# A change to a kernel

A Trainium2 kernel in Tile for eight cores. Each change is traced through the code before it is run; then its result is given, and at the end why.

## The inputs

From the reference program:

~~~python
kernel_name = 'mk_flamingo_gated_d1_seqx_r4_4ac406'
~~~

The reference program's inputs, by name, type and shape, before any split over the cores:

~~~text
x: bfloat16 [128, 128, 256]
ctx_1024: bfloat16 [128, 128, 256]
fside_Bx16xSxS2_0: bfloat16 [128, 16, 128, 128]
g_xattn: bfloat16 [1]
g_ffn: bfloat16 [1]
L0_xattn_Wq: bfloat16 [256, 256]
L0_xattn_bq: bfloat16 [256]
L0_xattn_Aq: bfloat16 [8, 256]
L0_xattn_Bq: bfloat16 [256, 8]
L0_xattn_Wk: bfloat16 [256, 256]
L0_xattn_bk: bfloat16 [256]
L0_xattn_Ak: bfloat16 [8, 256]
L0_xattn_Bk: bfloat16 [256, 8]
L0_xattn_Wv: bfloat16 [256, 256]
L0_xattn_bv: bfloat16 [256]
L0_xattn_Av: bfloat16 [8, 256]
L0_xattn_Bv: bfloat16 [256, 8]
L0_ffn_Wg: bfloat16 [256, 8]
L0_ffn_bg: bfloat16 [8]
L0_ffn_W1: bfloat16 [8, 256, 256]
L0_ffn_b1: bfloat16 [8, 256]
L0_ffn_W2: bfloat16 [8, 256, 256]
L0_ffn_b2: bfloat16 [8, 256]
~~~

## The kernel

This version passes the check below.

~~~python
from concourse import bass, mybir, masks
from concourse.libnrt import ArmIdentity
from concourse.kernels.custom_comms.operand import get_peer_info
from contextlib import ExitStack
F32, BF16, I32, U32 = mybir.dt.float32, mybir.dt.bfloat16, mybir.dt.int32, mybir.dt.uint32
ALU = mybir.AluOpType
ACTF = mybir.ActivationFunctionType
AX = mybir.AxisListType
ET = mybir.EngineType
NB = 16
GA, GB = 8, 6
GC = NB - GA - GB
EPS = 1e-5
BIG = 1e30
LO, HI = 1e-25, 1e25
SLOT = list(range(GA)) + [GA + GC + i for i in range(GB)] + [GA + i for i in range(GC)]
NF = 16
def input_shard_spec():
    return {}
def _chip_cores(n):
    return {ArmIdentity(k, n=n).logical: ArmIdentity(k, n=n).pa for k in range(n)}
def kernel(tc, ins, outs):
    nc = tc.nc
    ins = {k: v[tuple(slice(None) for _ in v.shape)] for k, v in ins.items()}
    x, ctx, bias = ins["x"], ins["ctx_1024"], ins["fside_Bx16xSxS2_0"]
    out = outs[0]
    cores = _chip_cores(128)
    with ExitStack() as st:
        pid = nc.sync.partition_id()
        const = st.enter_context(tc.tile_pool(name="const", bufs=1))
        acts = st.enter_context(tc.tile_pool(name="acts", bufs=1))
        io = st.enter_context(tc.tile_pool(name="io", bufs=3))
        bpool = st.enter_context(tc.tile_pool(name="bpool", bufs=4))
        wk = st.enter_context(tc.tile_pool(name="wk", bufs=2))
        ppool = st.enter_context(tc.tile_pool(name="ppool", bufs=2))
        sm = st.enter_context(tc.tile_pool(name="sm", bufs=2))
        psS = st.enter_context(tc.tile_pool(name="psS", bufs=1, space=bass.MemoryType.PSUM))
        psO = st.enter_context(tc.tile_pool(name="psO", bufs=1, space=bass.MemoryType.PSUM))
        psM = st.enter_context(tc.tile_pool(name="psM", bufs=3, space=bass.MemoryType.PSUM))
        dram = st.enter_context(tc.tile_pool(name="dram", bufs=1, space=bass.MemoryType.DRAM))
        x1 = acts.tile([128, NB, 256], F32, name="x1")
        rcpall = acts.tile([128, NB, 16], F32, name="rcpall")
        OW = NB * 256 + NF
        obuf = acts.tile([128, OW], BF16, name="obuf")
        recv = acts.tile([128, 7, OW], BF16, name="recv")
        st.enter_context(tc.manual_schedule())
        def load_xc(b0, n, dyn=None):
            s = bass.ds(pid * NB + b0, n) if dyn is None else bass.ds(dyn, n)
            xg = io.tile([128, 4, 256], BF16, name="xg", bufs=4)[:, 0:n, :]
            nc.sync.dma_start(out=xg, in_=x[s].rearrange("b q c -> q b c"))
            cg = io.tile([128, 4, 256], BF16, name="cg", bufs=2)[:, 0:n, :]
            nc.sync.dma_start(out=cg, in_=ctx[s].rearrange("b q c -> q b c"))
            return xg, cg
        def load_bias(b):
            bt = bpool.tile([128, 4, 512], BF16, name="bt")
            nc.sync.dma_start(out=bt[:], in_=bias[bass.ds(pid * NB + b, 1)].rearrange("o (r h) (q j) k -> (o h q) r (j k)", r=4, j=4))
            return bt
        warm = const.tile([128, 1], F32, name="warm")
        nc.vector.memset(warm[:], 0.0)
        nc.scalar.activation(warm[:], warm[:], ACTF.Exp)
        wl = {}
        for i, n in enumerate("kqv"):
            bb = recv[:, i, 1024:1040].rearrange("p (c r) -> p c r", c=2)
            a = recv[0:8, i, 512:768]
            if n != "v":
                nc.scalar.dma_start(out=bb, in_=ins[f"L0_xattn_B{n}"].rearrange("(c o) r -> o c r", c=2))
                nc.scalar.dma_start(out=a, in_=ins[f"L0_xattn_A{n}"][:, :])
            w = recv[:, i, 0:512].rearrange("p (c h) -> p c h", c=2)
            if n == "k":
                xcs = {0: load_xc(0, 4)}
            nc.sync.dma_start(out=w, in_=ins[f"L0_xattn_W{n}"].rearrange("(c o) h -> o c h", c=2))
            wl[n] = (w, a, bb)
        for key, t in (("B", wl["v"][2]), ("A", wl["v"][1])):
            nc.sync.dma_start(out=t, in_=ins["L0_xattn_Bv"].rearrange("(c o) r -> o c r", c=2) if key == "B" else ins["L0_xattn_Av"][:, :])
        bts = {0: load_bias(0)}
        xcs[1] = load_xc(4, 4)
        bts |= {b: load_bias(b) for b in (1, 2)}
        ident = const.tile([128, 128], BF16, name="ident")
        masks.make_identity(nc, ident[:])
        stage = const.tile([128, 128], BF16, name="stage")
        nc.vector.memset(stage[:], 0.0)
        pidx = const.tile([128, 1], I32, name="pidx")
        nc.gpsimd.iota(pidx[:], pattern=[[0, 1]], base=0, channel_multiplier=1)
        for i, n in enumerate("qk"):
            nc.gpsimd.dma_start(out=stage[2 * i:2 * i + 2, :].rearrange("c (r j) -> c r j", r=4),
                                in_=ins[f"L0_xattn_b{n}"].rearrange("(r c j) -> c r j", r=4, c=2))
        nc.gpsimd.dma_start(out=stage[4:20, :], in_=ins["L0_ffn_b1"].rearrange("e (c p) -> (e c) p", c=2))
        def row(name, n, key):
            t = const.tile([128, n], BF16, name=name)
            nc.gpsimd.dma_start(out=t[:], in_=ins[key].flatten().rearrange("(o n) -> o n", o=1).broadcast_to((128, n)))
            return t
        g2 = const.tile([128, 2], BF16, name="g2")
        for i, k in enumerate(("g_xattn", "g_ffn")):
            nc.gpsimd.dma_start(out=g2[:, i:i + 1], in_=ins[k].flatten().rearrange("(o n) -> o n", o=1).broadcast_to((128, 1)))
        bvrow = row("bvrow", 256, "L0_xattn_bv")
        pmask = const.tile([128, 2], F32, name="pmask")
        nc.vector.tensor_scalar(pidx[:], pidx[:], 4, 1, ALU.logical_shift_right, ALU.bitwise_and)
        nc.vector.tensor_copy(pmask[:, 1:2], pidx[:])
        nc.vector.tensor_scalar(pmask[:, 0:1], pmask[:, 1:2], -1.0, 1.0, ALU.mult, ALU.add)
        tg = const.tile([128, 2], F32, name="tg")
        wT = {}
        lora = {}
        def lora_b(n):
            i = "kqv".index(n)
            bb = wl[n][2]
            lora[n] = recv[0:8, i, 768:1024]
            bps = psM.tile([8, 256], BF16, name="pm")
            for c in range(2):
                nc.tensor.transpose(bps[:, c * 128:(c + 1) * 128], bb[:, c, :], ident[:])
            nc.scalar.activation(lora[n], bps[:], ACTF.Copy, scale=2.0)
        def weight(n):
            w, a, _ = wl[n]
            wt = const.tile([128, 2, 256], BF16, name=f"wt{n}")
            for hc in range(2):
                ps = psM.tile([128, 256], F32, name="pm")
                for oc in range(2):
                    nc.tensor.matmul(ps[:, oc * 128:(oc + 1) * 128], lhsT=w[:, oc, hc * 128:(hc + 1) * 128], rhs=ident[:],
                                     start=oc == 0, stop=False, skip_group_check=True)
                nc.tensor.matmul(ps[:], lhsT=a[:, hc * 128:(hc + 1) * 128], rhs=lora[n], start=False, stop=True, skip_group_check=True)
                if n == "v":
                    nc.scalar.activation(wt[:, hc, :], ps[:], ACTF.Copy, scale=tg[:, 0:1])
                else:
                    nc.scalar.activation(
                        wt[:, hc, :].rearrange("p (c r j) -> p c r j", c=2, r=4),
                        ps[:].rearrange("p (r c j) -> p c r j", r=4, c=2),
                        ACTF.Copy, scale=0.25 if n == "q" else 1.0)
            wT[n] = wt
        bcols = const.tile([128, 20], F32, name="bcols")
        def bias_columns():
            stp = psM.tile([128, 128], BF16, name="pm")
            nc.tensor.transpose(stp[:], stage[:], ident[:])
            nc.vector.tensor_copy(bcols[:], stp[:, 0:20])
            for c in range(2):
                nc.vector.tensor_scalar(bqm[:, 2 * c:2 * c + 2], pmask[:], bcols[:, c:c + 1], 0.25, ALU.mult, ALU.mult)
        bqm = const.tile([128, 4], F32, name="bqm")
        bcol = {"k": bcols[:, 2:4]}
        b1c = bcols[:, 4:20]
        bvt = const.tile([128, 256], F32, name="bvt")
        vaug = acts.tile([128, 8, 16, 17], BF16, name="vaug")
        nc.gpsimd.memset(vaug[:, :, :, 16:17], 1.0)
        ntA, ntB = GA + 7, GB + 7
        nc.vector.memset(obuf[:, NB * 256:OW], 0.0)
        nc.vector.memset(recv[:, :, NB * 256:OW], 0.0)
        def ob(b):
            return obuf[:, SLOT[b] * 256:SLOT[b] * 256 + 256]
        def norm_steps(srcs, dst, tag, eng, seng=None):
            n = len(srcs)
            mv = sm.tile([128, n, 2], F32, name=f"mv{tag}")
            w = sm.tile([128, n], F32, name=f"rw{tag}")
            y = sm.tile([128, n], F32, name=f"ry{tag}")
            t = sm.tile([128, n], F32, name=f"rt{tag}")
            s6 = sm.tile([128, n, 6], F32, name=f"s6{tag}")
            stats = [lambda i=i: nc.vector.bn_stats(s6[:, i, :], srcs[i]) for i in range(n)]
            stats += [lambda i=i: nc.vector.bn_aggr(mv[:, i, :], s6[:, i, :]) for i in range(n)]
            chain = [lambda: eng.tensor_scalar(w[:], mv[:, :, 1], EPS, None, ALU.add),
                     lambda: eng.tensor_scalar(y[:].bitcast(I32), w[:].bitcast(I32), -0.5, float(0x5F3759DF), ALU.mult, ALU.add),
                     lambda: eng.tensor_scalar(w[:], w[:], -0.5, None, ALU.mult)]
            for _ in range(2):
                chain += [lambda: eng.tensor_tensor(t[:], y[:], y[:], ALU.mult),
                          lambda: eng.tensor_tensor(t[:], t[:], w[:], ALU.mult)]
                if eng is nc.vector:
                    chain += [lambda: eng.scalar_tensor_tensor(y[:], t[:], 1.5, y[:], ALU.add, ALU.mult)]
                else:
                    chain += [lambda: eng.tensor_scalar(t[:], t[:], 1.5, None, ALU.add),
                              lambda: eng.tensor_tensor(y[:], t[:], y[:], ALU.mult)]
            scale = [lambda i=i: (seng or eng).tensor_scalar(dst[:, i, :], srcs[i], mv[:, i, 0:1], y[:, i:i + 1], ALU.subtract, ALU.mult)
                     for i in range(n)]
            return stats, chain, scale
        def run(*lists):
            for fs in lists:
                for f in fs:
                    f()
        def weave(chain, other):
            res, k = [], 0
            for i, f in enumerate(chain):
                res.append(f)
                k2 = (i + 1) * len(other) // len(chain)
                res += other[k:k2]
                k = k2
            return res + other[k:]
        def project(xc, n, va, eng, tag, split=False):
            xg, cg = xc
            N = n * 128
            xn = wk.tile([128, 4, 256], BF16, name="xn")[:, 0:n, :]
            xT = wk.tile([128, 2, 512], BF16, name="xT", bufs=1)[:, :, 0:N]
            cT = wk.tile([128, 2, 512], BF16, name="cT")[:, :, 0:N]
            kT = [wk.tile([128, 512], BF16, name=f"kT{c}")[:, 0:N] for c in range(2)]
            qbd = [wk.tile([128, 2, 512], BF16, name=f"qbd{c}")[:, :, 0:N] for c in range(2)]
            norm = norm_steps([xg[:, i, :] for i in range(n)], xn, tag, eng)
            def tr(src, dst):
                pt = psM.tile([128, 2, N], BF16, name="pm")
                for kc in range(2):
                    for i in range(n):
                        nc.tensor.transpose(pt[:, kc, i * 128:(i + 1) * 128], src[:, i, kc * 128:(kc + 1) * 128], ident[:])
                nc.vector.tensor_copy(dst, pt[:])
            def k(c):
                pk = psM.tile([128, N], F32, name="pm")
                for kc in range(2):
                    nc.tensor.matmul(pk[:], lhsT=wT["k"][:, kc, c * 128:(c + 1) * 128], rhs=cT[:, kc, :], start=kc == 0, stop=kc == 1)
                nc.scalar.activation(kT[c], pk[:], ACTF.Identity, bias=bcol["k"][:, c:c + 1])
            def q(c):
                pq = psM.tile([128, N], F32, name="pm")
                for kc in range(2):
                    nc.tensor.matmul(pq[:], lhsT=wT["q"][:, kc, c * 128:(c + 1) * 128], rhs=xT[:, kc, :], start=kc == 0, stop=kc == 1)
                for par in range(2):
                    if split and par == 1:
                        nc.vector.tensor_scalar(qbd[c][:, par, :], pq[:], pmask[:, par:par + 1], bqm[:, 2 * c + par:2 * c + par + 1], ALU.mult, ALU.add)
                    else:
                        nc.scalar.activation(qbd[c][:, par, :], pq[:], ACTF.Identity, bias=bqm[:, 2 * c + par:2 * c + par + 1], scale=pmask[:, par:par + 1])
            def v(i):
                m = min(2, n - i)
                pv = psM.tile([128, m, 256], F32, name="pm")
                for u in range(m):
                    for kc in range(2):
                        nc.tensor.matmul(pv[:, u, :], lhsT=cT[:, kc, (i + u) * 128:(i + u + 1) * 128], rhs=wT["v"][:, kc, :],
                                         start=u == 0 and kc == 0, stop=u == m - 1 and kc == 1, skip_group_check=True)
                nc.vector.tensor_tensor(
                    va[:, i:i + m, :, 0:16], pv[:].rearrange("p u (h d) -> p u h d", h=16),
                    bvt[:].rearrange("p (u h d) -> p u h d", u=1, h=16).broadcast_to((128, m, 16, 16)), ALU.add)
            return dict(res=(xg, kT, qbd), norm=norm, tr=[lambda: tr(cg, cT), lambda: tr(xn, xT)],
                        k=[lambda c=c: k(c) for c in range(2)], q=[lambda c=c: q(c) for c in range(2)],
                        v=[lambda i=i: v(i) for i in range(0, n, 2)])
        def scores(b, pr):
            xg, kT, qbd = pr
            i = b % 4
            bt = bts[b]
            S2 = [psS.tile([128, 2, 512], F32, name=f"S{i}") for i in range(2)]
            S = [S2[r // 2][:, r % 2, :] for r in range(4)]
            for c in range(2):
                for r in range(4):
                    nc.tensor.matmul(S[r][:, c * 256:(c + 1) * 256],
                                     lhsT=kT[c][32 * r:32 * r + 32, i * 128:(i + 1) * 128],
                                     rhs=qbd[c][32 * r:32 * r + 32, :, i * 128:(i + 1) * 128],
                                     start=c == 0, stop=False, skip_group_check=True)
            for r in range(4):
                sv = S[r].rearrange("k (p j) -> k p j", j=4)
                for j in range(4):
                    nc.tensor.matmul(sv[:, :, j], lhsT=bt[:, r, j * 128:(j + 1) * 128], rhs=ident[:],
                                     start=False, stop=j == 3, skip_group_check=True)
            P = ppool.tile([128, 4, 512], BF16, name="P")
            for i in range(2):
                nc.scalar.activation(P[:, 2 * i:2 * i + 2, :], S2[i][:], ACTF.Exp)
            return P
        def pv(P, va, rcp, xin, x1out):
            O = psO.tile([128, 16, 17], F32, name="O")
            for h in range(16):
                nc.tensor.matmul(O[:, h, :], lhsT=P[:, h // 4, (h % 4) * 128:(h % 4 + 1) * 128], rhs=va[:, h, :],
                                 start=h == 0, stop=h == 15, skip_group_check=True)
            nc.vector.reciprocal(rcp, O[:, :, 16])
            on = sm.tile([128, 16, 16], F32, name="on")
            nc.vector.tensor_tensor(on[:], O[:, :, 0:16], rcp.unsqueeze(2).broadcast_to((128, 16, 16)), ALU.mult)
            nc.gpsimd.tensor_tensor(x1out, on[:].rearrange("p h d -> p (h d)"), xin, ALU.add)
        def pre(x1s, x2, lg, eng=nc.vector):
            n = len(x1s)
            x2T = wk.tile([128, 2, 256], BF16, name="x2T")[:, :, 0:n * 128]
            norm = norm_steps(x1s, x2, f"f{n}", eng, nc.vector)
            def tr():
                pt = psM.tile([128, 2, n * 128], BF16, name="pm")
                for i in range(n):
                    for kc in range(2):
                        nc.tensor.transpose(pt[:, kc, i * 128:(i + 1) * 128], x2[:, i, kc * 128:(kc + 1) * 128], ident[:])
                nc.vector.tensor_copy(x2T, pt[:])
            def gate():
                L = psM.tile([128, n, 8], F32, name="pm")
                for i in range(n):
                    for kc in range(2):
                        nc.tensor.matmul(L[:, i, :], lhsT=x2T[:, kc, i * 128:(i + 1) * 128], rhs=wg[:, kc, :],
                                         start=i == 0 and kc == 0, stop=i == n - 1 and kc == 1, skip_group_check=True)
                nc.vector.tensor_tensor(lg, L[:], bgrow[:].unsqueeze(1).broadcast_to((128, n, 8)), ALU.add)
            return dict(x2T=x2T, norm=norm, tr=tr, gate=gate)
        def onehot(lg, n, oh):
            bl = lambda t: t.unsqueeze(2).broadcast_to((128, n, 8))
            mx = sm.tile([128, n], F32, name=f"mx{n}")
            eq = sm.tile([128, n, 8], F32, name=f"eq{n}")
            return [lambda: nc.vector.tensor_reduce(mx[:], lg, AX.X, ALU.max),
                    lambda: nc.vector.tensor_tensor(eq[:], lg, bl(mx[:]), ALU.is_equal),
                    lambda: nc.vector.tensor_tensor(eq[:], eq[:], desc[:].unsqueeze(1).broadcast_to((128, n, 8)), ALU.mult),
                    lambda: nc.vector.tensor_reduce(mx[:], eq[:], AX.X, ALU.max),
                    lambda: nc.vector.tensor_tensor(oh, eq[:], bl(mx[:]), ALU.is_equal)]
        def dispatch(g, lg, x2, nb):
            nt = nb + 7
            bc = lambda t: t.unsqueeze(1).broadcast_to((128, nb, 8))
            oh = sm.tile([128, nb, 8], BF16, name=f"oh{g}", bufs=1)
            pos = sm.tile([128, nb], U32, name=f"pos{g}", bufs=1)
            te = sm.tile([128, nt], I32, name=f"te{g}", bufs=1)
            t8 = [sm.tile([128, 8], F32, name=f"t8{i}{g}", bufs=1) for i in range(4)]
            cnt, incl, base, zero8 = t8
            ci = sm.tile([128, 8], I32, name=f"ci{g}", bufs=1)
            ps_ = sm.tile([128, nb, 8], F32, name=f"ps_{g}", bufs=1)
            posf = sm.tile([128, nb], F32, name=f"posf{g}", bufs=1)
            tj = sm.tile([128, nt, 8], F32, name=f"tj{g}", bufs=1)
            tef = sm.tile([128, nt], F32, name=f"tef{g}", bufs=1)
            C = []
            def count():
                C.append(psM.tile([128, nb + 1, 8], F32, name="pm"))
                nc.tensor.matmul(C[0][:, 0:nb, :], lhsT=trif[:], rhs=oh[:], start=True, stop=False, skip_group_check=True)
                for i in range(nb):
                    nc.tensor.matmul(C[0][:, i + 1:nb + 1, :], lhsT=ones[:], rhs=oh[:, i:i + 1, :].broadcast_to((128, nb - i, 8)),
                                     start=False, stop=i == nb - 1, skip_group_check=True)
            v = nc.vector
            where = [lambda: v.tensor_scalar(ci[:], C[0][:, nb, :], 127.0, None, ALU.add),
                     lambda: v.memset(zero8[:], 0.0),
                     lambda: v.tensor_scalar(ci[:], ci[:], 7, 7, ALU.logical_shift_right, ALU.logical_shift_left),
                     lambda: v.tensor_copy(cnt[:], ci[:]),
                     lambda: v.tensor_tensor_scan(incl[:], cnt[:], zero8[:], 0.0, ALU.add, ALU.add),
                     lambda: v.tensor_tensor(base[:], incl[:], cnt[:], ALU.subtract),
                     lambda: v.tensor_tensor(ps_[:], C[0][:, 0:nb, :], bc(base[:]), ALU.add),
                     lambda: v.tensor_tensor(ps_[:], ps_[:], oh[:], ALU.mult),
                     lambda: v.tensor_reduce(posf[:], ps_[:], AX.X, ALU.add),
                     lambda: v.tensor_copy(pos[:], posf[:]),
                     lambda: v.tensor_tensor(tj[:], jt[:, 0:nt].unsqueeze(2).broadcast_to((128, nt, 8)),
                                             incl[:].unsqueeze(1).broadcast_to((128, nt, 8)), ALU.is_ge),
                     lambda: v.tensor_reduce(tef[:], tj[:], AX.X, ALU.add),
                     lambda: v.tensor_scalar(te[:], tef[:], 7.0, None, ALU.min)]
            sc = []
            def scatter(i):
                d = nc.gpsimd.indirect_dma_start(
                    out=xsort[:], out_offset=bass.IndirectOffsetOnAxis(ap=pos[:, i:i + 1], axis=0),
                    in_=x2[:, i, :], in_offset=None)
                for p in sc:
                    tc.declare_no_dep(d.ins, p.ins, reason="positions are unique")
                sc.append(d)
            return dict(pos=pos, te=te, hot=onehot(lg[:], nb, oh[:]), count=count, where=where,
                        scatter=[lambda i=i: scatter(i) for i in range(nb)])
        def load_sorted(nt, t0=0, t1=None):
            xs = []
            for t in range(t0, t1 or nt, 8):
                n = min(8, nt - t)
                buf = bpool.tile([128, 4, 512], BF16, name="bt")[:].rearrange("p a (b c) -> p (a b) c", c=256)
                nc.sync.dma_start(out=buf[:, 0:n, :], in_=xsort[t * 128:(t + n) * 128, :].rearrange("(t p) c -> p t c", p=128))
                xs += [buf[:, i, :] for i in range(n)]
            return xs
        def tiles(g, nt, te, xs, hooks, eng):
            es, xsTs, hTs, ybuf, phs, late = [], {}, {}, [None], [None], []
            def tr(j):
                if j % 8 == 0:
                    _, vals = nc.values_load_multi_w_load_instructions(
                        te[0:1, j:min(j + 8, nt)], engines=[ET.PE, ET.Activation, ET.DVE], min_val=0, max_val=7,
                        skip_runtime_bounds_check_because="a sum of at most 8 comparisons, clamped to 7")
                    es.extend(vals)
                pt = psM.tile([128, 2, 128], BF16, name="pm")
                for kc in range(2):
                    nc.tensor.transpose(pt[:, kc, :], xs[j][:, kc * 128:(kc + 1) * 128], ident[:])
                xsTs[j] = sm.tile([128, 2, 128], BF16, name="xsT", bufs=4)
                nc.vector.tensor_copy(xsTs[j][:], pt[:])
            def mm1(j):
                e = es[j]
                if j % 2 == 0:
                    phs[0] = psS.tile([128, 2, 512], F32, name=f"S{j // 2 % 2}")
                ph = phs[0][:, j % 2, 0:256].rearrange("p (c t) -> p c t", c=2)
                for ic in range(2):
                    for kc in range(2):
                        nc.tensor.matmul(ph[:, ic, :], lhsT=w1[:, bass.ds(e, 1), kc, ic * 128:(ic + 1) * 128].rearrange("p o i -> p (o i)"),
                                         rhs=xsTs[j][:, kc, :], start=ic == 0 and kc == 0, stop=ic == 1 and kc == 1, skip_group_check=True)
                hTs[j] = sm.tile([128, 2, 128], BF16, name="hT", bufs=3)
                for ic in range(2):
                    nc.scalar.activation(hTs[j][:, ic, :], ph[:, ic, :], ACTF.Gelu, bias=b1c[:, bass.ds(e * 2 + ic, 1)])
            def mm2(j):
                e = es[j]
                py = psM.tile([128, 256], F32, name="pm")
                for ic in range(2):
                    nc.tensor.matmul(py[:], lhsT=hTs[j][:, ic, :], rhs=w2[:, bass.ds(e, 1), ic, :].rearrange("p o i -> p (o i)"), start=ic == 0, stop=ic == 1)
                if j % 8 == 0:
                    ybuf[0] = bpool.tile([128, 4, 512], BF16, name="bt")[:].rearrange("p a (b c) -> p (a b) c", c=256)
                nc.vector.scalar_tensor_tensor(ybuf[0][:, j % 8, :], py[:], tg[:, 1:2], b2t[:, bass.ds(e * 256, 256)], ALU.mult, ALU.add)
                if j % 4 == 3 or j == nt - 1:
                    t = j // 4 * 4
                    src = ybuf[0][:, t % 8:j % 8 + 1, :]
                    late.append(lambda: eng.dma_start(out=ysort[g][t * 128:(j + 1) * 128, :].rearrange("(t p) c -> p t c", p=128), in_=src))
            for j in range(nt + 3):
                if j < nt:
                    tr(j)
                if 0 <= j - 2 < nt:
                    mm1(j - 2)
                if late:
                    late.pop()()
                if 0 <= j - 3 < nt:
                    mm2(j - 3)
                for f in hooks.get(j, ()):
                    f()
            late.pop()()
        def gather(g, b0, nb, pos):
            yts = {}
            def get(i):
                yts[i] = sm.tile([128, 256], BF16, name="yt", bufs=8)
                nc.gpsimd.indirect_dma_start(
                    out=yts[i][:], out_offset=None, in_=ysort[g][:],
                    in_offset=bass.IndirectOffsetOnAxis(ap=pos[:, i:i + 1], axis=0))
            def add(i):
                nc.vector.tensor_tensor(ob(b0 + i), x1[:, b0 + i, :], yts[i][:], ALU.add)
            return [lambda i=i: get(i) for i in range(nb)], [lambda i=i: add(i) for i in range(nb)]
        def dense(lg, x2T, n, x1s, outs_):
            N = n * 128
            hot = onehot(lg, n, ohp[:, 0:n, 0:8])
            ohT = sm.tile([128, 256], BF16, name="ohT", bufs=1)[:, 0:N]
            ohm = sm.tile([128, 256], BF16, name="ohm", bufs=1)[:, 0:N]
            pyc = []
            def prep():
                pt = psM.tile([128, N], BF16, name="pm")
                for i in range(n):
                    nc.tensor.transpose(pt[:, i * 128:(i + 1) * 128], ohp[:, i, :], ident[:])
                nc.vector.tensor_copy(ohT, pt[:])
                nc.vector.tensor_scalar(ohm, pt[:], -1.0, None, ALU.add)
            hTs, phs = {}, [None]
            def mm1(e):
                if e % 2 == 0:
                    phs[0] = psS.tile([128, 2, 512], F32, name=f"S{e // 2 % 2}")
                ph = phs[0][:, e % 2, 0:2 * N].rearrange("p (c t) -> p c t", c=2)
                for ic in range(2):
                    for kc in range(2):
                        nc.tensor.matmul(ph[:, ic, :], lhsT=w1[:, e, kc, ic * 128:(ic + 1) * 128], rhs=x2T[:, kc, :],
                                         start=ic == 0 and kc == 0, stop=False, skip_group_check=True)
                    nc.tensor.matmul(ph[:, ic, :], lhsT=bsel[:, e, :], rhs=ohm, start=False, stop=ic == 1, skip_group_check=True)
                hTs[e] = sm.tile([128, 2, 256], BF16, name="hTd", bufs=3)[:, :, 0:N]
                for ic in range(2):
                    nc.scalar.activation(hTs[e][:, ic, :], ph[:, ic, :], ACTF.Gelu, bias=b1c[:, 2 * e + ic:2 * e + ic + 1])
            def mm2(e):
                for i in range(n):
                    for ic in range(2):
                        nc.tensor.matmul(pyc[0][:, i, :], lhsT=hTs[e][:, ic, i * 128:(i + 1) * 128], rhs=w2[:, e, ic, :],
                                         start=False, stop=e == 7 and i == n - 1 and ic == 1, skip_group_check=True)
            def start():
                pyc.append(psO.tile([128, n, 256], F32, name="O"))
                for i in range(n):
                    nc.tensor.matmul(pyc[0][:, i, :], lhsT=ohT[:, i * 128:(i + 1) * 128], rhs=b2p[:], start=i == 0, stop=False, skip_group_check=True)
            def main():
                mm1(0)
                start()
                for e in range(1, 10):
                    if e < 8:
                        mm1(e)
                    if e >= 2:
                        mm2(e - 2)
            def evac():
                for i in range(n):
                    nc.vector.scalar_tensor_tensor(outs_[i], pyc[0][:, i, :], tg[:, 1:2], x1s[i], ALU.mult, ALU.add)
            return hot, prep, main, evac
        span = {"A": (0, GA, 0), "C": (GA, GA + GC, 0), "B": (GA + GC, NB, NF)}
        first = {"A": 0, "B": GA, "C": GA + GB}
        def pieces(g, cuts):
            s0, s1, f = span[g]
            e = [0] + cuts + [s1 - s0]
            return [(s0 + i, s0 + j, slice((s0 + i) * 256, (s0 + j) * 256 + (f if s0 + j == s1 else 0))) for i, j in zip(e, e[1:])]
        out_r = out[:, :, :].rearrange("(r b) q c -> q r b c", r=8)
        def ship(g, part, sems, cc, enter=False):
            s0, s1, cs = part
            b0 = first[g] + s0 - span[g][0]
            cols = slice(s0 * 256, s1 * 256)
            for arm in tc.SwitchCoreId([ET.Pool, ET.SP], n=128):
                me = arm.logical % 8
                base = arm.logical - me
                if me != 0:
                    info = get_peer_info(arm.pa, cores[base])
                    cc.remote_dma(recv[:, me - 1, cs], obuf[:, cs], remote_sem=sems[me // 4],
                                  pid=info.peer_pid, routing_id=info.peer_routing_id, dma_engine_mask=info.peer_dma_mask)
                else:
                    if enter:
                        cc.wait_entry_barrier(synchronizes=[recv[:]])
                    nc.sync.dma_start(out=out_r[:, 0, b0:b0 + s1 - s0, :], in_=obuf[:, cols].rearrange("p (b c) -> p b c", c=256))
                    for sem, r0, r1 in ((sems[0], 1, 4), (sems[1], 4, 8)):
                        total = sum(bin(get_peer_info(cores[base + r], cores[base]).peer_dma_mask).count("1") for r in range(r0, r1))
                        cc.wait_inc(sem, total, acquire=[recv[:, r0 - 1:r1 - 1, cs]])
                        for r in range(r0, r1):
                            nc.sync.dma_start(out=out_r[:, r, b0:b0 + s1 - s0, :], in_=recv[:, r - 1, cols].rearrange("p (b c) -> p b c", c=256))
        x2g = {"A": wk.tile([128, GA, 256], BF16, name="x2A", bufs=1), "B": wk.tile([128, GB, 256], BF16, name="x2B", bufs=1),
               "C": wk.tile([128, GC, 256], BF16, name="x2C", bufs=1)}
        lgg = {"A": sm.tile([128, GA, 8], F32, name="lgA", bufs=1), "B": sm.tile([128, GB, 8], F32, name="lgB", bufs=1),
               "C": sm.tile([128, GC, 8], F32, name="lgC", bufs=1)}
        def group(b):
            return "A" if b < GA else "B" if b < GA + GB else "C"
        Ps, pres, proj = {}, {}, {}
        before = {b: [] for b in range(NB + 2)}
        behind = {b: [] for b in range(NB + 2)}
        late_pool = {b: [] for b in range(NB + 2)}
        late_dve = {b: [] for b in range(NB + 2)}
        def finish_pv(b):
            pv(Ps[b], vaug[:, b % 8], rcpall[:, b, :], proj[b // 4]["res"][0][:, b % 4, :], x1[:, b, :])
        def new_pre(p, eng=nc.vector):
            g = group(p)
            i = p - first[g]
            pres[p] = pre([x1[:, p, :], x1[:, p + 1, :]], x2g[g][:, i:i + 2, :], lgg[g][:, i:i + 2, :], eng)
            return pres[p]
        def step(b):
            if b + 3 < NB:
                bts[b + 3] = load_bias(b + 3)
            if b % 4 == 0 and b + 8 < NB:
                xcs[b // 4 + 2] = load_xc(b + 8, 4)
            s, pg = b % 4, b // 4 + 1
            other, chain, head, tail = [], [], [], []
            if pg < 4:
                p = proj[pg]
                behind[b] += (p["tr"], p["k"], p["q"][0:1] + p["v"][0:1], p["q"][1:] + p["v"][1:])[s] if pg > 1 or s > 1 else (p["tr"][0:1], p["tr"][1:] + p["k"])[s]
            if s == 1 and pg + 1 < 4:
                proj[pg + 1] = project(xcs[pg + 1], 4, vaug[:, 4 * ((pg + 1) % 2):4 * ((pg + 1) % 2) + 4], nc.gpsimd, "a")
            if s in (1, 2) and pg + 1 < 4:
                n = proj[pg + 1]["norm"]
                i = s - 1
                other += n[0][2 * i:2 * i + 2] + n[0][4 + 2 * i:6 + 2 * i]
                if i == 1:
                    late_pool[b] += n[1] + n[2][0:1]
                    late_pool[b + 1] += n[2][1:]
            if b % 2 == 1 and b >= 3:
                n = new_pre(b - 3)["norm"]
                head, chain, tail = n[0], n[1], n[2]
                behind[b].append(pres[b - 3]["tr"])
                behind[b + 1].insert(0, pres[b - 3]["gate"])
            Ps[b] = scores(b, proj[b // 4]["res"])
            if b == GA + 2:
                late_dve[b] += dA["hot"]
            if b == GA + 3:
                dA["count"]()
                other = weave(dA["where"], weave(chain, other) if chain else other)
                chain = []
                late_pool[b] += dA["scatter"][0:2]
                late_pool[b + 1] += dA["scatter"][2:5]
                late_pool[b + 2] += dA["scatter"][5:]
            run(head, weave(chain, other) if chain else other, tail, before[b])
            if b > 0:
                finish_pv(b - 1)
            run(behind[b], late_dve[b], late_pool[b])
        proj[0] = p0 = project(xcs[0], 4, vaug[:, 0:4], nc.vector, "a0", True)
        lora_b("k")
        run(p0["norm"][0], p0["tr"][0:1])
        weight("k")
        bias_columns()
        lora_b("q")
        run(p0["norm"][1], p0["norm"][2])
        weight("q")
        run(p0["k"], p0["tr"][1:], p0["q"])
        lora_b("v")
        nc.scalar.activation(tg[:], g2[:], ACTF.Tanh)
        weight("v")
        nc.vector.tensor_scalar(bvt[:], bvrow[:], tg[:, 0:1], None, ALU.mult)
        run(p0["v"])
        proj[1] = project(xcs[1], 4, vaug[:, 4:8], nc.vector, "a0")
        run(*proj[1]["norm"])
        ones = const.tile([128, 128], BF16, name="ones")
        nc.gpsimd.memset(ones[:], 1.0)
        trif = const.tile([128, 128], BF16, name="trif")
        nc.gpsimd.affine_select(trif[:], ones[:], pattern=[[1, 128]], base=0, channel_multiplier=-1,
                                compare_op=ALU.is_gt, fill=0.0)
        bgrow = row("bgrow", 8, "L0_ffn_bg")
        wg = const.tile([128, 2, 8], BF16, name="wg")
        nc.gpsimd.dma_start(out=wg[:], in_=ins["L0_ffn_Wg"].rearrange("(k p) e -> p k e", k=2))
        b2p = const.tile([128, 256], BF16, name="b2p")
        nc.vector.memset(b2p[:], 0.0)
        nc.gpsimd.dma_start(out=b2p[0:8, :], in_=ins["L0_ffn_b2"][:, :])
        b2t = const.tile([128, 2048], BF16, name="b2t")
        w1 = const.tile([128, 8, 2, 256], BF16, name="w1")
        w2 = const.tile([128, 8, 2, 256], BF16, name="w2")
        xsort = dram.tile([ntA * 128, 256], BF16, name="xsort")
        ysort = {"A": dram.tile([ntA * 128, 256], BF16, name="ysortA"), "B": dram.tile([ntB * 128, 256], BF16, name="ysortB")}
        zt = const.tile([128, 256], BF16, name="zt")
        nc.vector.memset(zt[:], 0.0)
        desc = const.tile([128, 8], F32, name="desc")
        for e in range(8):
            nc.vector.memset(desc[:, e:e + 1], float(8 - e))
        jt = const.tile([128, 16], F32, name="jt")
        ji = const.tile([128, 16], I32, name="ji")
        nc.gpsimd.iota(ji[:], pattern=[[128, 16]], base=0, channel_multiplier=0)
        nc.vector.tensor_copy(jt[:], ji[:])
        bsel = const.tile([128, 8, 128], BF16, name="bsel")
        nc.gpsimd.memset(bsel[:], BIG)
        nc.gpsimd.affine_select(bsel[:], bsel[:], pattern=[[-1, 8], [0, 128]], base=0, channel_multiplier=1,
                                compare_op=ALU.is_equal, fill=0.0)
        ohp = const.tile([128, 2, 128], BF16, name="ohp")
        nc.vector.memset(ohp[:], 0.0)
        dA = dispatch("A", lgg["A"], x2g["A"], GA)
        dB = dispatch("B", lgg["B"], x2g["B"], GB)
        with tc.collective(replica_groups=[list(range(8))], shared_outs=[recv[:]], sems=14) as cc:
            sems = [cc.sems[i:i + 2] for i in range(0, 14, 2)]
            for b in range(NB):
                if b == 3:
                    nc.sync.dma_start(out=b2t[:], in_=ins["L0_ffn_b2"].flatten().rearrange("(o n) -> o n", o=1).broadcast_to((128, 2048)))
                if b == 7:
                    before[b].append(lambda: nc.vector.tensor_scalar(b2t[:], b2t[:], tg[:, 1:2], None, ALU.mult))
                if b in (4, 5):
                    h = ntA // 2 if b == 4 else ntA - ntA // 2
                    r0 = 0 if b == 4 else ntA // 2
                    nc.sync.dma_start(out=xsort[r0 * 128:(r0 + h) * 128, :].rearrange("(t p) c -> p t c", p=128),
                                      in_=zt[:].rearrange("p (t c) -> p t c", t=1).broadcast_to((128, h, 256)))
                if 8 <= b < 12:
                    w, n = ((w1, "1"), (w2, "2"))[(b - 8) // 2]
                    h = 4 * (b % 2)
                    nc.sync.dma_start(out=w[:, h:h + 4], in_=ins[f"L0_ffn_W{n}"][h:h + 4].rearrange("e (k p) i -> p e k i", k=2))
                if b == 15:
                    xsA = load_sorted(ntA)
                step(b)
            def flag():
                ok = sm.tile([128, NB * 16], BF16, name="okt", bufs=1)
                rv = rcpall[:].rearrange("p b h -> p (b h)")
                nc.vector.tensor_scalar(ok[:], rv, LO, None, ALU.is_ge)
                nc.vector.scalar_tensor_tensor(ok[:], rv, HI, ok[:], ALU.is_le, ALU.mult)
                okm = sm.tile([128, 1], F32, name="okm", bufs=1)
                nc.vector.tensor_reduce(okm[:], ok[:], AX.X, ALU.min)
                nc.vector.tensor_scalar(obuf[:, NB * 256:NB * 256 + 1], okm[:], -1.0, 1.0, ALU.mult, ALU.add)
            xsB = []
            nC = new_pre(14, nc.gpsimd)
            w, cC = dB["where"], nC["norm"][1]
            hotC, prepC, mainC, evacC = dense(lgg["C"][:], nC["x2T"], GC, [x1[:, GA + GB + i, :] for i in range(GC)], [ob(GA + GB + i) for i in range(GC)])
            tiles("A", ntA, dA["te"], xsA, {
                0: [lambda: finish_pv(15)] + behind[16], 1: dB["hot"][0:2], 2: dB["hot"][2:], 3: [dB["count"]], 4: w[0:4], 5: w[4:7],
                6: w[7:10] + dB["scatter"], 7: w[10:], 8: nC["norm"][0] + cC, 13: nC["norm"][2] + [lambda: xsB.extend(load_sorted(ntB, 0, 8))],
                14: [nC["tr"]], 15: [nC["gate"]], 16: hotC[0:2], 17: hotC[2:]}, nc.sync)
            xsB += load_sorted(ntB, 8)
            prepC()
            gA, aA = gather("A", 0, GA, dA["pos"])
            pA, pB, (pC,) = pieces("A", [2, 5]), pieces("B", [2, 4]), pieces("C", [])
            run(gA)
            hooks = {5 + i: [f] for i, f in enumerate(aA)}
            hooks[6].append(lambda: ship("A", pA[0], sems[0], cc, True))
            hooks[9].append(lambda: ship("A", pA[1], sems[1], cc))
            hooks[12].append(lambda: ship("A", pA[2], sems[2], cc))
            hooks.setdefault(14, []).append(flag)
            tiles("B", ntB, dB["te"], xsB, hooks, nc.gpsimd)
            gB, aB = gather("B", GA, GB, dB["pos"])
            run(gB)
            mainC()
            for i in range(3):
                run(aB[2 * i:2 * i + 2])
                ship("B", pB[i], sems[3 + i], cc)
            evacC()
            fl = sm.tile([128, 1], F32, name="fl", bufs=1)
            nc.vector.tensor_reduce(fl[:], recv[:, :, NB * 256:NB * 256 + 1].rearrange("p r o -> p (r o)"), AX.X, ALU.max)
            flb = sm.tile([128, 1], BF16, name="flb", bufs=1)
            nc.vector.tensor_tensor(flb[:], fl[:], obuf[:, NB * 256:NB * 256 + 1], ALU.max)
            fp = psM.tile([128, 1], F32, name="pm")
            nc.tensor.matmul(fp[:], lhsT=ones[:], rhs=flb[:], start=True, stop=True)
            fi = sm.tile([128, 1], I32, name="fi", bufs=1)
            nc.vector.tensor_copy(fi[:], fp[:])
            ship("C", pC, sems[6], cc)
        bad = nc.values_load(fi[0:1, 0:1], min_val=0, max_val=128)
        with tc.If(bad > 0):
            with tc.For_i(0, 128) as b:
                xc = load_xc(0, 1, dyn=b)
                bn = recv[:, 0, 0:2048].rearrange("p (h k) -> p h k", h=16)
                nc.sync.dma_start(out=bn, in_=bias[bass.ds(b, 1)].rearrange("o h q k -> (o q) h k"))
                p = project(xc, 1, vaug[:, 0:1], nc.vector, "a1")
                xg, kT, qbd = p["res"]
                run(*p["norm"], p["tr"], p["k"], p["q"], p["v"])
                Sb = x1[:, 2:10, :].rearrange("p b c -> p (b c)").rearrange("p (h k) -> p h k", h=16)
                for r in range(4):
                    S = psS.tile([128, 2, 512], F32, name=f"S{r % 2}")[:, 0, :].rearrange("p (h k) -> p h k", h=4)
                    for c in range(2):
                        for par in range(2):
                            nc.tensor.matmul(S[:, 2 * c + par, :], lhsT=qbd[c][32 * r:32 * r + 32, par, :],
                                             rhs=kT[c][32 * r:32 * r + 32, :], start=c == 0 and par == 0, stop=c == 1 and par == 1,
                                             skip_group_check=True)
                    nc.vector.tensor_tensor(Sb[:, 4 * r:4 * r + 4, :], S, bn[:, 4 * r:4 * r + 4, :], ALU.add)
                m = sm.tile([128, 16], F32, name="fbm", bufs=1)
                nc.vector.tensor_reduce(m[:], Sb, AX.X, ALU.max)
                nc.vector.tensor_tensor(Sb, Sb, m[:].unsqueeze(2).broadcast_to((128, 16, 128)), ALU.subtract)
                Pq = recv[:, 1, 0:2048].rearrange("p (h k) -> p h k", h=16)
                nc.scalar.activation(Pq, Sb, ACTF.Exp)
                P = ppool.tile([128, 4, 512], BF16, name="P")
                for r in range(4):
                    pt = psM.tile([128, 512], BF16, name="pm")
                    for h in range(4):
                        nc.tensor.transpose(pt[:, h * 128:(h + 1) * 128], Pq[:, 4 * r + h, :], ident[:])
                    nc.vector.tensor_copy(P[:, r, :], pt[:])
                pv(P, vaug[:, 0], rcpall[:, 0, :], xg[:, 0, :], x1[:, 0, :])
                x2f = wk.tile([128, 1, 256], BF16, name="x2f", bufs=1)
                lgf = sm.tile([128, 1, 8], F32, name="lgf", bufs=1)
                p = pre([x1[:, 0, :]], x2f[:], lgf[:])
                run(*p["norm"], [p["tr"], p["gate"]])
                of = sm.tile([128, 256], BF16, name="of", bufs=1)
                hot, prep, main, evac = dense(lgf[:], p["x2T"], 1, [x1[:, 0, :]], [of[:]])
                run(hot, [prep, main, evac])
                nc.sync.dma_start(out=out[bass.ds(b, 1)].rearrange("o q c -> (o q) c"), in_=of[:])
~~~

## The check

Each version is built for the chip and then run in the instruction-level simulator with its race detector on. The run must end, and the outputs must be finite and agree with the reference within bounds. A version can fail by a data race, a semaphore race, a deadlock, NaN or inf, wrong values, a read of memory that it has not written, or a refusal by the build. The simulator fills memory that was never written with NaN and refuses most reads of bytes that still belong to an earlier tile. Tile gives a tile its slot at its first write; tiles of one tag take their slots in the order in which the code first writes them, while other ready work may be reordered; a deadlock over slots is found when the kernel is built. The race detector takes semaphore waits and drains, with what follows from them, as order. Queue order serves between TensorE's matmuls and transposes, except in the row-tile case below; on another engine it does not order a compute instruction's write after an earlier compute instruction's read, whatever the distance. It also counts as data races, when nothing orders them, two engines on one PSUM bank and 32-partition quadrant, reads included; two matmuls from different row tiles of one tiling mode into one bank and quadrant; and two Pool instructions in which different Q7 cores both read or both write the same 16 partitions, the cores being counted from each operand's start partition. A wait on an engine's compute instruction covers its earlier compute instructions. Most reads of SBUF or PSUM bytes last written under another tensor's name are refused, padding included.

## Change 1, to the kernel above

~~~diff
--- before.py
+++ after.py
@@ -60,12 +60,13 @@
         nc.scalar.activation(warm[:], warm[:], ACTF.Exp)
         wl = {}
         for i, n in enumerate("kqv"):
-            bb = recv[:, i, 1024:1040].rearrange("p (c r) -> p c r", c=2)
-            a = recv[0:8, i, 512:768]
+            room = obuf if n == "v" else recv[:, i, :]
+            bb = room[:, 1024:1040].rearrange("p (c r) -> p c r", c=2)
+            a = room[0:8, 512:768]
             if n != "v":
                 nc.scalar.dma_start(out=bb, in_=ins[f"L0_xattn_B{n}"].rearrange("(c o) r -> o c r", c=2))
                 nc.scalar.dma_start(out=a, in_=ins[f"L0_xattn_A{n}"][:, :])
-            w = recv[:, i, 0:512].rearrange("p (c h) -> p c h", c=2)
+            w = room[:, 0:512].rearrange("p (c h) -> p c h", c=2)
             if n == "k":
                 xcs = {0: load_xc(0, 4)}
             nc.sync.dma_start(out=w, in_=ins[f"L0_xattn_W{n}"].rearrange("(c o) h -> o c h", c=2))
@@ -101,9 +102,8 @@
         wT = {}
         lora = {}
         def lora_b(n):
-            i = "kqv".index(n)
             bb = wl[n][2]
-            lora[n] = recv[0:8, i, 768:1024]
+            lora[n] = (obuf if n == "v" else recv[:, "kqv".index(n), :])[0:8, 768:1024]
             bps = psM.tile([8, 256], BF16, name="pm")
             for c in range(2):
                 nc.tensor.transpose(bps[:, c * 128:(c + 1) * 128], bb[:, c, :], ident[:])
@@ -178,7 +178,7 @@
                 res += other[k:k2]
                 k = k2
             return res + other[k:]
-        def project(xc, n, va, eng, tag, split=False):
+        def project(xc, n, va, eng, tag, seng=None):
             xg, cg = xc
             N = n * 128
             xn = wk.tile([128, 4, 256], BF16, name="xn")[:, 0:n, :]
@@ -186,27 +186,29 @@
             cT = wk.tile([128, 2, 512], BF16, name="cT")[:, :, 0:N]
             kT = [wk.tile([128, 512], BF16, name=f"kT{c}")[:, 0:N] for c in range(2)]
             qbd = [wk.tile([128, 2, 512], BF16, name=f"qbd{c}")[:, :, 0:N] for c in range(2)]
-            norm = norm_steps([xg[:, i, :] for i in range(n)], xn, tag, eng)
-            def tr(src, dst):
-                pt = psM.tile([128, 2, N], BF16, name="pm")
+            norm = norm_steps([xg[:, i, :] for i in range(n)], xn, tag, eng, seng)
+            def tr(src, dst, i0=0, i1=n):
+                M = (i1 - i0) * 128
+                pt = psM.tile([128, 2, M], BF16, name="pm")
                 for kc in range(2):
-                    for i in range(n):
-                        nc.tensor.transpose(pt[:, kc, i * 128:(i + 1) * 128], src[:, i, kc * 128:(kc + 1) * 128], ident[:])
-                nc.vector.tensor_copy(dst, pt[:])
+                    for i in range(i0, i1):
+                        nc.tensor.transpose(pt[:, kc, (i - i0) * 128:(i - i0 + 1) * 128], src[:, i, kc * 128:(kc + 1) * 128], ident[:])
+                nc.vector.tensor_copy(dst[:, :, i0 * 128:i1 * 128], pt[:])
             def k(c):
                 pk = psM.tile([128, N], F32, name="pm")
                 for kc in range(2):
                     nc.tensor.matmul(pk[:], lhsT=wT["k"][:, kc, c * 128:(c + 1) * 128], rhs=cT[:, kc, :], start=kc == 0, stop=kc == 1)
                 nc.scalar.activation(kT[c], pk[:], ACTF.Identity, bias=bcol["k"][:, c:c + 1])
-            def q(c):
-                pq = psM.tile([128, N], F32, name="pm")
+            def q(c, i0=0, i1=n, split=False):
+                cols = slice(i0 * 128, i1 * 128)
+                pq = psM.tile([128, (i1 - i0) * 128], F32, name="pm")
                 for kc in range(2):
-                    nc.tensor.matmul(pq[:], lhsT=wT["q"][:, kc, c * 128:(c + 1) * 128], rhs=xT[:, kc, :], start=kc == 0, stop=kc == 1)
+                    nc.tensor.matmul(pq[:], lhsT=wT["q"][:, kc, c * 128:(c + 1) * 128], rhs=xT[:, kc, cols], start=kc == 0, stop=kc == 1)
                 for par in range(2):
                     if split and par == 1:
-                        nc.vector.tensor_scalar(qbd[c][:, par, :], pq[:], pmask[:, par:par + 1], bqm[:, 2 * c + par:2 * c + par + 1], ALU.mult, ALU.add)
+                        nc.vector.tensor_scalar(qbd[c][:, par, cols], pq[:], pmask[:, par:par + 1], bqm[:, 2 * c + par:2 * c + par + 1], ALU.mult, ALU.add)
                     else:
-                        nc.scalar.activation(qbd[c][:, par, :], pq[:], ACTF.Identity, bias=bqm[:, 2 * c + par:2 * c + par + 1], scale=pmask[:, par:par + 1])
+                        nc.scalar.activation(qbd[c][:, par, cols], pq[:], ACTF.Identity, bias=bqm[:, 2 * c + par:2 * c + par + 1], scale=pmask[:, par:par + 1])
             def v(i):
                 m = min(2, n - i)
                 pv = psM.tile([128, m, 256], F32, name="pm")
@@ -217,7 +219,7 @@
                 nc.vector.tensor_tensor(
                     va[:, i:i + m, :, 0:16], pv[:].rearrange("p u (h d) -> p u h d", h=16),
                     bvt[:].rearrange("p (u h d) -> p u h d", u=1, h=16).broadcast_to((128, m, 16, 16)), ALU.add)
-            return dict(res=(xg, kT, qbd), norm=norm, tr=[lambda: tr(cg, cT), lambda: tr(xn, xT)],
+            return dict(res=(xg, kT, qbd), norm=norm, trx=lambda *r: tr(xn, xT, *r), qr=q, tr=[lambda: tr(cg, cT), lambda: tr(xn, xT)],
                         k=[lambda c=c: k(c) for c in range(2)], q=[lambda c=c: q(c) for c in range(2)],
                         v=[lambda i=i: v(i) for i in range(0, n, 2)])
         def scores(b, pr):
@@ -518,58 +520,64 @@
             if b > 0:
                 finish_pv(b - 1)
             run(behind[b], late_dve[b], late_pool[b])
-        proj[0] = p0 = project(xcs[0], 4, vaug[:, 0:4], nc.vector, "a0", True)
+        proj[0] = p0 = project(xcs[0], 4, vaug[:, 0:4], nc.vector, "a0")
         lora_b("k")
-        run(p0["norm"][0], p0["tr"][0:1])
+        run(*p0["norm"], p0["tr"][0:1])
         weight("k")
         bias_columns()
         lora_b("q")
-        run(p0["norm"][1], p0["norm"][2])
         weight("q")
-        run(p0["k"], p0["tr"][1:], p0["q"])
-        lora_b("v")
-        nc.scalar.activation(tg[:], g2[:], ACTF.Tanh)
-        weight("v")
-        nc.vector.tensor_scalar(bvt[:], bvrow[:], tg[:, 0:1], None, ALU.mult)
-        run(p0["v"])
-        proj[1] = project(xcs[1], 4, vaug[:, 4:8], nc.vector, "a0")
-        run(*proj[1]["norm"])
-        ones = const.tile([128, 128], BF16, name="ones")
-        nc.gpsimd.memset(ones[:], 1.0)
-        trif = const.tile([128, 128], BF16, name="trif")
-        nc.gpsimd.affine_select(trif[:], ones[:], pattern=[[1, 128]], base=0, channel_multiplier=-1,
-                                compare_op=ALU.is_gt, fill=0.0)
-        bgrow = row("bgrow", 8, "L0_ffn_bg")
-        wg = const.tile([128, 2, 8], BF16, name="wg")
-        nc.gpsimd.dma_start(out=wg[:], in_=ins["L0_ffn_Wg"].rearrange("(k p) e -> p k e", k=2))
-        b2p = const.tile([128, 256], BF16, name="b2p")
-        nc.vector.memset(b2p[:], 0.0)
-        nc.gpsimd.dma_start(out=b2p[0:8, :], in_=ins["L0_ffn_b2"][:, :])
-        b2t = const.tile([128, 2048], BF16, name="b2t")
-        w1 = const.tile([128, 8, 2, 256], BF16, name="w1")
-        w2 = const.tile([128, 8, 2, 256], BF16, name="w2")
-        xsort = dram.tile([ntA * 128, 256], BF16, name="xsort")
-        ysort = {"A": dram.tile([ntA * 128, 256], BF16, name="ysortA"), "B": dram.tile([ntB * 128, 256], BF16, name="ysortB")}
-        zt = const.tile([128, 256], BF16, name="zt")
-        nc.vector.memset(zt[:], 0.0)
-        desc = const.tile([128, 8], F32, name="desc")
-        for e in range(8):
-            nc.vector.memset(desc[:, e:e + 1], float(8 - e))
-        jt = const.tile([128, 16], F32, name="jt")
-        ji = const.tile([128, 16], I32, name="ji")
-        nc.gpsimd.iota(ji[:], pattern=[[128, 16]], base=0, channel_multiplier=0)
-        nc.vector.tensor_copy(jt[:], ji[:])
-        bsel = const.tile([128, 8, 128], BF16, name="bsel")
-        nc.gpsimd.memset(bsel[:], BIG)
-        nc.gpsimd.affine_select(bsel[:], bsel[:], pattern=[[-1, 8], [0, 128]], base=0, channel_multiplier=1,
-                                compare_op=ALU.is_equal, fill=0.0)
-        ohp = const.tile([128, 2, 128], BF16, name="ohp")
-        nc.vector.memset(ohp[:], 0.0)
+        p0["trx"](0, 1)
+        run(p0["k"])
+        for c in range(2):
+            p0["qr"](c, 0, 1, True)
+        def first_v():
+            lora_b("v")
+            nc.scalar.activation(tg[:], g2[:], ACTF.Tanh)
+            weight("v")
+            nc.vector.tensor_scalar(bvt[:], bvrow[:], tg[:, 0:1], None, ALU.mult)
+        behind[0] += [lambda: p0["trx"](1, 4), lambda: p0["qr"](0, 1, 4, True), lambda: p0["qr"](1, 1, 4, True), first_v] + p0["v"]
+        proj[1] = project(xcs[1], 4, vaug[:, 4:8], nc.gpsimd, "a0", nc.vector)
+        late_dve[0] += proj[1]["norm"][0]
+        late_pool[0] += proj[1]["norm"][1]
+        before[1] += proj[1]["norm"][2]
         dA = dispatch("A", lgg["A"], x2g["A"], GA)
         dB = dispatch("B", lgg["B"], x2g["B"], GB)
         with tc.collective(replica_groups=[list(range(8))], shared_outs=[recv[:]], sems=14) as cc:
             sems = [cc.sems[i:i + 2] for i in range(0, 14, 2)]
             for b in range(NB):
+                if b == 2:
+                    ones = const.tile([128, 128], BF16, name="ones")
+                    nc.gpsimd.memset(ones[:], 1.0)
+                    trif = const.tile([128, 128], BF16, name="trif")
+                    nc.gpsimd.affine_select(trif[:], ones[:], pattern=[[1, 128]], base=0, channel_multiplier=-1,
+                                            compare_op=ALU.is_gt, fill=0.0)
+                    bgrow = row("bgrow", 8, "L0_ffn_bg")
+                    wg = const.tile([128, 2, 8], BF16, name="wg")
+                    nc.gpsimd.dma_start(out=wg[:], in_=ins["L0_ffn_Wg"].rearrange("(k p) e -> p k e", k=2))
+                    b2p = const.tile([128, 256], BF16, name="b2p")
+                    nc.vector.memset(b2p[:], 0.0)
+                    nc.gpsimd.dma_start(out=b2p[0:8, :], in_=ins["L0_ffn_b2"][:, :])
+                    b2t = const.tile([128, 2048], BF16, name="b2t")
+                    w1 = const.tile([128, 8, 2, 256], BF16, name="w1")
+                    w2 = const.tile([128, 8, 2, 256], BF16, name="w2")
+                    xsort = dram.tile([ntA * 128, 256], BF16, name="xsort")
+                    ysort = {"A": dram.tile([ntA * 128, 256], BF16, name="ysortA"), "B": dram.tile([ntB * 128, 256], BF16, name="ysortB")}
+                    zt = const.tile([128, 256], BF16, name="zt")
+                    nc.vector.memset(zt[:], 0.0)
+                    desc = const.tile([128, 8], F32, name="desc")
+                    for e in range(8):
+                        nc.vector.memset(desc[:, e:e + 1], float(8 - e))
+                    jt = const.tile([128, 16], F32, name="jt")
+                    ji = const.tile([128, 16], I32, name="ji")
+                    nc.gpsimd.iota(ji[:], pattern=[[128, 16]], base=0, channel_multiplier=0)
+                    nc.vector.tensor_copy(jt[:], ji[:])
+                    bsel = const.tile([128, 8, 128], BF16, name="bsel")
+                    nc.gpsimd.memset(bsel[:], BIG)
+                    nc.gpsimd.affine_select(bsel[:], bsel[:], pattern=[[-1, 8], [0, 128]], base=0, channel_multiplier=1,
+                                            compare_op=ALU.is_equal, fill=0.0)
+                    ohp = const.tile([128, 2, 128], BF16, name="ohp")
+                    nc.vector.memset(ohp[:], 0.0)
                 if b == 3:
                     nc.sync.dma_start(out=b2t[:], in_=ins["L0_ffn_b2"].flatten().rearrange("(o n) -> o n", o=1).broadcast_to((128, 2048)))
                 if b == 7:
~~~

### Trace

1. Hunks in order.
 - Weight load: for "v", `room` is `obuf`, so W, A and B go to columns 0:512, 512:768 (rows 0:8) and 1024:1040. "k" and "q" stay in `recv`.
 - `lora_b`: "v" now goes to `obuf[0:8, 768:1024]`.
 - `project`: `split` becomes `seng`; `tr` and `q` take an image range `i0, i1`; `trx` and `qr` are exported.
 - Start-up: only image 0 gets xT and qbd before the loop. The rest, with all v work, goes to `behind[0]`. proj[1]'s norm moves to `late_dve[0]`, `late_pool[0]` and `before[1]`, its chain on Pool.
 - Constants (`ones` to `ohp`) move to `b == 2`, inside the collective.

2. `obuf` ranges: 0:512, 512:768, 768:1024 and 1024:1040 are disjoint, and obuf has OW = 4096 + 16 columns. The memset covers only 4096:4112. `room[0:8, 512:768]` has the same shape as before, so the lhsT (K = 8) and the rhs `lora[n]` both start at partition 0. Each is written under the name obuf before its read: W, A and B by `nc.sync.dma_start`, lora by the Copy activation.

3. Can stale weights in obuf be shipped? Piece A covers slots 0..7, columns 0:2048. `ob(b)` for b = 0..7 writes 256 columns each with SLOT[b] = b, so columns 0:1040 are rewritten in full before each ship. `ship("A", pA[0])` follows adds 0 and 1 in `hooks[6]`, with slots 0 and 1 written at hooks 5 and 6. The overwrite comes after the read by `weight("v")` in step 0, a dependence on one tile that Tile tracks.

4. Why obuf at all: `first_v` now runs inside `tc.collective(... shared_outs=[recv[:]])`. Is any use of recv left inside before the ships? `lora_b("k")`, `weight("k")`, `lora_b("q")` and `weight("q")` all stand before the `with`, and the memset of recv's flag columns is earlier still. The only recv lines inside are the ships and the final flag reduce. This closes on the code order.

5. Image ranges. `trx(0, 1)`: M = 128, pt is [128, 2, 128], and the destination is `dst[:, :, 0:128]`. `trx(1, 4)`: M = 384, pt holds 2 × 384 × 2 B = 1536 B, inside one bank; the indices (i − i0) run 0..2 and the destination is 128:512. The defaults give 0..n as before; for the fallback n = 1, M = 128. `qr(c, 1, 4)`: pq is 384 fp32 = 1536 B, rhs is `xT[:, kc, 128:512]`, and the output is `qbd[c][:, par, 128:512]`. Shapes agree. The `tensor_scalar` with pmask and bqm as fp32 [128,1] scalars reads PSUM and writes SBUF: one tensor input, legal. ScalarE and VectorE both read pq's bank, which the Trainium skill's PSUM page counts as a collision when simultaneous. Tile serialises same-bank accesses of two engines within a tile.

6. Step 0. `scores(0, ...)` reads kT columns 0:128 (`run(p0["k"])` made all 512) and qbd columns 0:128, made by `qr(c, 0, 1, True)` for both c and both par. Nothing unwritten is read. Then `behind[0]` runs `trx(1,4)`, two `qr`, `first_v`, two v pieces, then proj[1]'s `tr[0:1]`, which step(0) appended. `scores(1)` in step 1 reads qbd 128:256, written by then. `finish_pv(0)` in step 1 reads vaug[0], whose v piece ran in `behind[0]`, with the ones column from the earlier memset.

7. Inside `first_v`: lora, tanh to tg, `weight("v")` reading tg, bvt, then `p0["v"]` reading wT["v"] and bvt. wT["v"] exists before the lambdas look it up. First other uses of tg are at b = 7 or later.

8. proj[1] norm: stats on VectorE in `late_dve[0]`, chain on Pool in `late_pool[0]`, scale by `nc.vector` in `before[1]`. Step 1 runs `before[1]` before `behind[1]`, which holds `tr[1:]` of xn. Are the chain's ops legal on Pool? They touch only SBUF (mv, w, y, t), and `eng is nc.vector` is false, so the tensor_scalar plus tensor_tensor form is used. In-place operands keep every partition on its own Q7 core. The scale reads xg, mv and y, all starting at partition 0.

9. Slots, under manual order. xT has bufs=1: proj[0]'s last read is `qr(1, 1, 4)` in `behind[0]`, and proj[1]'s first write is in `behind[1]`. cT (2): proj[0] is read by v before proj[1]'s tr; proj[2] comes in step 4. xn (2): proj[2] writes in step 2, after `trx(1,4)`. Tag a0 in sm has bufs=2 and exactly two users. cg (2): step 0 loads the third, freed by `tr(cg, cT)` of proj[0] before the loop; the fourth, at step 4, needs proj[1]'s tr in `behind[0]`. xg has 4 buffers. kT and qbd reuse at proj[2] comes after scores(3). pm tiles are evacuated inside each helper that this change touches, so three slots suffice. No cycle.

10. Moved constants: could a name be read before b = 2? `dispatch` is called earlier, but jt, trif, ones, xsort and desc appear only inside lambdas or inner functions. First uses: wg and bgrow in the gate of `behind[4]`; b2t at b = 3; zt and xsort at b = 4; w1 at 8; desc at 10; trif at 11; b2p, bsel and ohp after the loop. `for e in range(8)` rebinds no loop variable that a later line relies on. Each has a first write in the block or a later DMA before use, and const gains no bytes.

11. Neighbours on Pool at b = 2: memset, affine_select, iota and DMAs, all from partition 0 on whole tiles; `b2p[0:8]` is loaded over a VectorE memset, one tile, so ordered. The moved DMAs, issued from Pool inside the collective, touch neither recv nor its semaphores.

12. Weighing: the riskiest new access is the v weights lying in obuf while the collective is open. The overwrite of each piece's own columns before its `ship("A", ...)` closes it, and the split qbd is complete for each image before its `scores`. No fault was found on the printed lines; how the collective's entry treats earlier work is not printed. The forecast is a pass.

Verdict before the run: it passes the check (chance of passing: 87 in 100).

### Result

The version passed the check.

## Why change 1 passed

A near version failed with a data race:

~~~text
concourse.bass_interp.WorkerRaceCondition: Worker process crashed during simulation: 1 (exit code 1)
Worker 1 raised bass_rust.RaceCondition: Multi-core race on recv_131: prior op issued by core 0, current op issued by core 3 (detected on core 0)
WRITE(recv_131) without proper synchronization with prior op READ(recv_131) which is core 0 PE instruction #143, but this WRITE is only synchronized with core 0 PE instructions through #50.
Prior Instruction I-5504 :  PE Ldweights wait:S[DMAHW7_88]>=16 in=[dt.bfloat16@recv_131_set+8224:[[28784, 128], [1, 128]]] tile_size=(128, 128) tile_position=(0, 0)  layer=timed_kernel
[cut]
~~~

From that version to this one:

~~~diff
--- before.py
+++ after.py
@@ -61,10 +61,11 @@
         wl = {}
         for i, n in enumerate("kqv"):
-            bb = recv[:, i, 1024:1040].rearrange("p (c r) -> p c r", c=2)
-            a = recv[0:8, i, 512:768]
+            room = obuf if n == "v" else recv[:, i, :]
+            bb = room[:, 1024:1040].rearrange("p (c r) -> p c r", c=2)
+            a = room[0:8, 512:768]
             if n != "v":
                 nc.scalar.dma_start(out=bb, in_=ins[f"L0_xattn_B{n}"].rearrange("(c o) r -> o c r", c=2))
                 nc.scalar.dma_start(out=a, in_=ins[f"L0_xattn_A{n}"][:, :])
-            w = recv[:, i, 0:512].rearrange("p (c h) -> p c h", c=2)
+            w = room[:, 0:512].rearrange("p (c h) -> p c h", c=2)
             if n == "k":
                 xcs = {0: load_xc(0, 4)}
@@ -102,7 +103,6 @@
         lora = {}
         def lora_b(n):
-            i = "kqv".index(n)
             bb = wl[n][2]
-            lora[n] = recv[0:8, i, 768:1024]
+            lora[n] = (obuf if n == "v" else recv[:, "kqv".index(n), :])[0:8, 768:1024]
             bps = psM.tile([8, 256], BF16, name="pm")
             for c in range(2):
~~~

The change moves `first_v` into `behind[0]`, so `lora_b("v")` and `weight("v")` now run after `with tc.collective(... shared_outs=[recv[:]])` is entered. Peers write core 0's `recv` by `remote_dma(recv[:, me - 1, cs], ...)`, so core 0's own uses of `recv` as scratch must be ordered before those writes.

The line that keeps it right is `room = obuf if n == "v" else recv[:, i, :]`, with its partner in `lora_b`: the v weights lie in `obuf`, which no peer writes. The k and q weights stay in `recv`, but their reads stand before the `with`.

The near version differs only there. Its message names a core 0 PE `Ldweights` reading `recv_131` at offset 8224, counted in bf16 elements like the step 28784 = 7 × 4112. That is 2 × 4112, so the read is `recv[:, 2, 0:128]`, the start of W in the v slot. Core 3 writes `recv[:, 2, cs]`, the v slot, and is synchronised with core 0's PE only through #50, while the read is #143. The read is the weight load of `lhsT=w[:, oc, hc * 128:(hc + 1) * 128]` at oc = hc = 0 in `weight("v")`, inside `first_v`. With a weight load and a multiply counted for each TensorE call, #50 ends `weight("q")`, the last PE work on `recv` before the `with`, and #143 is this load. The rule, from the message: a peer's write must be ordered after this core's earlier reads.

On a chip. No chip run of this version is shown, and a pass in the simulator leaves that open.

The trace in hindsight. Step 4 decided it: it asks "Is any use of recv left inside before the ships?" and finds the k and q reads before the `with`, the v reads moved to `obuf`. It does not say what would break; the near run shows that a read inside is not covered by what the peers wait for.

Step 2's disjoint columns hold on recount. Step 3's "columns 0:1040 are rewritten in full before each ship" is too wide: `pA[0]` sends 0:512 when only slots 0 and 1 are rewritten. What holds, and suffices, is that each ship's own columns are rewritten before it. Step 12 left open how the collective's entry treats earlier work; the near run shows that the peer's write is ordered after core 0's PE work through #50, which takes in all the k and q reads of `recv`.

To carry over. When work is moved past the opening of a collective whose shared buffer doubles as scratch, check that every local read or write of that buffer that must come before the peers' writes still stands before the opening, has been given a private buffer, or is otherwise ordered before those writes.
